# A change to a kernel

A Trainium2 kernel in Tile. Each change is traced through the code before it is run; then its result is given, and at the end why.

## The inputs

From the reference program:

~~~python
kernel_name = 'mk_adj_seq_d4_adj_256_b119c5'
~~~

The reference program's inputs, by name, type and shape:

~~~text
x: float32 [3327, 256]
adj: int32 [3327, 3327]
L0_gnn_Wt: float32 [64, 256]
L0_gnn_bt: float32 [64]
L0_gnn_Wa: float32 [1, 64]
L0_gnn_ba: float32 [1]
L0_gnn_Wp: float32 [256, 64]
L0_gnn_bp: float32 [256]
L0_gnn_gamma: float32 [256]
L0_gnn_beta: float32 [256]
L1_gnn_w_qkv: float32 [256, 768]
L1_gnn_w_proj: float32 [256, 256]
L1_gnn_b_proj: float32 [256]
L1_gnn_w1: float32 [256, 1024]
L1_gnn_b1: float32 [1024]
L1_gnn_w2: float32 [1024, 256]
L1_gnn_b2: float32 [256]
L1_gnn_g1: float32 [256]
L1_gnn_be1: float32 [256]
L1_gnn_g2: float32 [256]
L1_gnn_be2: float32 [256]
L2_gnn_w_qkv: float32 [256, 768]
L2_gnn_w_proj: float32 [256, 256]
L2_gnn_b_proj: float32 [256]
L2_gnn_w1: float32 [256, 1024]
L2_gnn_b1: float32 [1024]
L2_gnn_w2: float32 [1024, 256]
L2_gnn_b2: float32 [256]
L2_gnn_g1: float32 [256]
L2_gnn_be1: float32 [256]
L2_gnn_g2: float32 [256]
L2_gnn_be2: float32 [256]
L3_gnn_w_qkv: float32 [256, 768]
L3_gnn_w_proj: float32 [256, 256]
L3_gnn_b_proj: float32 [256]
L3_gnn_w1: float32 [256, 1024]
L3_gnn_b1: float32 [1024]
L3_gnn_w2: float32 [1024, 256]
L3_gnn_b2: float32 [256]
L3_gnn_g1: float32 [256]
L3_gnn_be1: float32 [256]
L3_gnn_g2: float32 [256]
L3_gnn_be2: float32 [256]
~~~

## The kernel

This version passes the check below. Parts that the changes do not touch are left out, as marked.

~~~python
from contextlib import ExitStack
import concourse.bass as bass
import concourse.tile as tile
from concourse import mybir
from concourse.masks import make_identity
from concourse._compat import with_exitstack
FP = mybir.dt.float32
BF = mybir.dt.bfloat16
I32 = mybir.dt.int32
AF = mybir.ActivationFunctionType
ALU = mybir.AluOpType
AX = mybir.AxisListType
PSUM = bass.MemoryType.PSUM
DRAM = bass.MemoryType.DRAM
P = 128
N = 3327
D = 256
HEADS = 8
HD = D // HEADS
FF = 1024
H0 = 64
LAYERS = (1, 2, 3)
EPS = 1e-5
NEG0 = -9000000000000000.0
DROP = -1e30
NONE_LEFT = -5e29
NB = (N + P - 1) // P
ROWS = [min(P, N - i * P) for i in range(NB)]
GROUPS = [list(range(g, min(g + 4, NB))) for g in range(0, NB, 4)]
SW = 1024
SCH = [(c, min(SW, N - c)) for c in range(0, N, SW)]
TB = 4
U32 = mybir.dt.uint32
CAPS = [40, 24, 22, 21, 20, 20, 19, 19, 18, 18, 17, 17, 17,
        16, 16, 15, 15, 15, 14, 14, 13, 13, 12, 12, 11, 10]
LMAX = CAPS[0]
NSEG = 16
SEG = NB * P // NSEG
PADDED = NB * P
KVW = {1: 528, 2: 512, 3: 512}
T1W = 2 * D + LMAX
# ... lines 42 to 47 stand in the diff
    const = ctx.enter_context(tc.tile_pool(name="const", bufs=1))
    dram = ctx.enter_context(tc.tile_pool(name="dram", bufs=1, space=DRAM))
    ps_big = ctx.enter_context(tc.tile_pool(name="ps_big", bufs=2, space=PSUM))
    ps_tr = ctx.enter_context(tc.tile_pool(name="ps_tr", bufs=2, space=PSUM))
    ps_acc = ctx.enter_context(tc.tile_pool(name="ps_acc", bufs=2, space=PSUM))
    small = ctx.enter_context(tc.tile_pool(name="small", bufs=4))
    ident = const.tile([P, P], FP, name="ident")
    make_identity(nc, ident)
    ident_bf = const.tile([P, P], BF, name="ident_bf")
    nc.vector.tensor_copy(ident_bf, ident)
    ones = const.tile([P, P], FP, name="ones")
    nc.vector.memset(ones, 1.0)
    mhalf = const.tile([P, 4], FP, name="mhalf")
    nc.vector.memset(mhalf, -0.5)
    x_sb = const.tile([P, NB, D], FP, name="x_sb")
    nc.vector.memset(x_sb[96:P, NB - 1, :], 0.0)
    mask_dr = [dram.tile([ROWS[i], N], BF, name=f"mask{i}") for i in range(NB)]
    def rsigma(mv, n, name):
        r = small.tile([P, 4], FP, tag="rsig", name=f"rsig_{name}")
        nc.gpsimd.tensor_scalar(r[:, :n], mv[:, :n, 1], EPS, None, ALU.add)
        nc.gpsimd.tensor_tensor(r[:, :n], r[:, :n], mhalf[:, :n], ALU.pow)
        return r
    def moments(views, name):
        mv = small.tile([P, 4, 2], FP, tag="mv", name=f"mv_{name}")
        for j, v in enumerate(views):
            st = small.tile([P, 6], FP, tag="st", name=f"st_{name}_{j}")
# ... lines 74 to 76 left out
    with tc.tile_pool(name="l0", bufs=1) as l0, tc.tile_pool(name="l0w", bufs=2) as l0w:
# ... lines 78 to 81 left out
        row = l0.tile([1, 3 * D + 2 * H0 + 1], FP, name="row")
        at = {}
        o = 0
        for name, n in (("gamma", D), ("beta", D), ("bp", D), ("bt", H0), ("Wa", H0), ("ba", 1)):
            src = ins[f"L0_gnn_{name}"]
            nc.sync.dma_start(row[:, o:o + n], src if len(src.shape) == 2 else src[None, :])
            at[name] = row[:, o:o + n]
# ... lines 89 to 93 left out
        pt = ps_tr.tile([P, TB, P], FP, tag="tr", name="pt_w")
        for c in range(2):
            nc.tensor.transpose(pt[:, c, :H0], wt_raw[:, c * P:(c + 1) * P], ident[:H0, :H0])
            nc.tensor.transpose(pt[:H0, 2 + c, :], wp_raw[:, c, :], ident)
        nc.vector.tensor_copy(wtT, pt[:, 0:2, :H0])
        nc.vector.tensor_copy(wpT.rearrange("h (c p) -> h c p", p=P), pt[:H0, 2:4, :])
        def over_partitions(name, n):
            t = l0.tile([P, n], FP, name=f"b_{name}")
            ps = ps_acc.tile([P, D], FP, tag="acc", name=f"pb_{name}")
            nc.tensor.matmul(ps[:, :n], ones[0:1, :], at[name], start=True, stop=True)
            nc.scalar.copy(t, ps[:, :n])
# ... lines 105 to 111 left out
        for blocks in GROUPS:
            g = blocks[0]
            gr = sum(ROWS[i] for i in blocks)
            pb = ps_big.tile([P, 2, 512], FP, tag="big", name=f"px_{g}")
            for j, i in enumerate(blocks):
                for c in range(2):
                    nc.tensor.transpose(pb[:, c, j * P:j * P + ROWS[i]],
                                        x_sb[:ROWS[i], i, c * P:(c + 1) * P],
                                        ident[:ROWS[i], :ROWS[i]])
            xT = l0w.tile([P, 2, 512], FP, tag="xT", name=f"xT_{g}")
            nc.vector.tensor_copy(xT[:, :, :gr], pb[:, :, :gr])
            for j, i in enumerate(blocks):
# ... lines 124 to 128 left out
                nc.tensor.matmul(ps[:r, :H0], ones[0:1, :r], at["bt"], start=False, stop=True)
                nc.scalar.copy(h_sb[:r, i, :H0], ps[:r, :H0])
# ... lines 131 to 137 left out
        big = [P, NB, H0]
# ... lines 139 to 146 left out
        for i in range(NB):
# ... lines 148 to 156 left out
            for k0 in range(0, NB, 8):
                ks = list(range(k0, min(k0 + 8, NB)))
                pt = ps_tr.tile([P, 8, P], BF, tag="tr", name=f"ptb_{i}_{k0}")
# ... lines 160 to 203 left out
        for i in range(NB):
            r = ROWS[i]
            pt = ps_tr.tile([P, TB, P], FP, tag="tr", name=f"ptn_{i}")
# ... lines 207 to 218 left out
    wts = ctx.enter_context(tc.tile_pool(name="wts", bufs=1))
    mkp = ctx.enter_context(tc.tile_pool(name="mkp", bufs=2))
    scp = ctx.enter_context(tc.tile_pool(name="scp", bufs=2))
    ptp = ctx.enter_context(tc.tile_pool(name="ptp", bufs=4))
    work = ctx.enter_context(tc.tile_pool(name="work", bufs=2))
# ... lines 224 to 226 left out
    def load_weights(L):
        w = {}
        def get(name):
            return ins[f"L{L}_gnn_{name}"]
        cols = work.tile([16, P], FP, tag="cols", name=f"cols_{L}")
# ... lines 232 to 240 left out
        pt = ps_tr.tile([P, TB, P], FP, tag="tr", name=f"ptc_{L}")
# ... lines 242 to 256 left out
        pb = ps_big.tile([P, 2, 512], FP, tag="big", name=f"pn_{L}_{g}")
# ... lines 258 to 264 left out
        hT = work.tile([P, 2, 512], FP, tag="hT", name=f"hT_{L}_{g}")
        norm_T(hT, pb, w["g1"], w["be1"], gr)
        for which, dst in ((0, qT), (1, kT)):
            pq = ps_big.tile([P, 2, 512], FP, tag="big", name=f"pq_{L}_{g}_{which}")
# ... lines 269 to 284 left out
    class Block:
# ... lines 286 to 292 left out
            self.den = small.tile([P, HEADS], FP, tag="den", name=f"den_{self.id}")
        def scores(self, h):
            r, i = self.r, self.i
            p0, c = (h % 4) * HD, h // 4
            S = self.S[h] = scp.tile([P, N], FP, tag="S", name=f"S_{self.id}_{h}")
            part = small.tile([P, len(SCH)], FP, tag="part", name=f"part_{self.id}_{h}")
            for n, (c0, cw) in enumerate(SCH):
                pb = ps_big.tile([P, 2, 512], FP, tag="big", name=f"ps_{self.id}_{h}_{n}")
                pb = pb.rearrange("p a b -> p (a b)")
# ... lines 302 to 314 left out
        def values(self, h):
# ... lines 316 to 318 left out
            S = self.S.pop(h)
# ... lines 320 to 324 left out
            before = None
            for n, ks in enumerate(GROUPS):
                pt = ps_tr.tile([P, TB, P], FP, tag="tr", name=f"pt_{self.id}_{h}_{n}")
# ... lines 328 to 332 left out
                for j0, j1, kr in ((0, full, P), (full, len(ks), ROWS[-1])):
                    if j1 > j0:
                        copy = nc.scalar.copy if n % 2 == 0 else nc.vector.tensor_copy
# ... lines 336 to 338 left out
                before = ks, sT
# ... lines 340 to 344 left out
        def project(self):
            r, w = self.r, self.w
            some = small.tile([P, HEADS], FP, tag="some", name=f"some_{self.id}")
# ... lines 348 to 356 left out
            pt = ps_tr.tile([P, TB, P], FP, tag="tr", name=f"pto_{self.id}")
# ... lines 358 to 365 left out
            nc.tensor.matmul(ps[:r], ones[0:1, :r], w["b_proj"], start=False, stop=True)
            xi = x_sb[:r, self.i, :]
            nc.vector.tensor_add(xi, xi, ps[:r])
        def norm(self):
# ... lines 370 to 374 left out
            pt = ps_tr.tile([P, TB, P], FP, tag="tr", name=f"ptf_{self.id}")
# ... lines 376 to 379 left out
        def up(self):
            r, w = self.r, self.w
            pb = ps_big.tile([P, 2, 512], FP, tag="big", name=f"pu_{self.id}")
            pb = pb.rearrange("p a (b c) -> p (a b) c", c=P)
            for f in range(FF // P):
                for c in range(2):
                    nc.tensor.matmul(pb[:, f, :r], w["w1"][:, c, f * P:(f + 1) * P],
                                     self.fT[:, c, :r], start=(c == 0), stop=(c == 1))
            self.gT = work.tile([P, FF // P, P], FP, tag="gT", name=f"gT_{self.id}")
            for f in range(FF // P):
                nc.scalar.activation(self.gT[:, f, :r], pb[:, f, :r], AF.Gelu_apprx_tanh,
                                     bias=w["b1"][:, f:f + 1])
        def down(self):
            r, w, i = self.r, self.w, self.i
            ps = ps_acc.tile([P, D], FP, tag="acc", name=f"pd_{self.id}")
            for f in range(FF // P):
                nc.tensor.matmul(ps[:r], self.gT[:, f, :r], w["w2"][:, f, :],
                                 start=(f == 0), stop=False)
            nc.tensor.matmul(ps[:r], ones[0:1, :r], w["b2"], start=False, stop=True)
            xi = x_sb[:r, i, :]
            nc.vector.tensor_add(xi, xi, ps[:r])
            if self.L == LAYERS[-1]:
                nc.sync.dma_start(out[i * P:i * P + r, :], xi)
    for L in LAYERS:
        w = load_weights(L)
        for blocks in GROUPS:
            qkv(L, w, blocks)
        late = []
        before = None
        for i in range(NB):
            b = Block(L, w, i)
            for h in range(HEADS):
                scores = b.scores(h)
                if before is not None:
                    pb, ph = before
                    next(scores)
                    next(scores)
                    for _ in pb.values(ph):
                        next(scores, None)
                    if late:
                        late.pop(0)()
                    if ph == HEADS - 1:
                        late = pb.rest()
                for _ in scores:
                    pass
                before = (b, h)
        b, h = before
        for _ in b.values(h):
# ... lines 428 to 431 left out
def kernel_body(ctx: ExitStack, tc: tile.TileContext, ins, out: bass.AP):
    nc = tc.nc
    keep = ctx.enter_context(tc.tile_pool(name="s_keep", bufs=1))
    dram = ctx.enter_context(tc.tile_pool(name="s_dram", bufs=1, space=DRAM))
# ... lines 436 to 443 left out
def sparse_path(ctx, tc, ins, out, dram, flag):
    nc = tc.nc
    const = ctx.enter_context(tc.tile_pool(name="s_const", bufs=1))
    small = ctx.enter_context(tc.tile_pool(name="s_small", bufs=4))
    ident = const.tile([P, P], FP, name="s_ident")
    make_identity(nc, ident)
    ident_bf = const.tile([P, P], BF, name="s_ident_bf")
    nc.vector.tensor_copy(ident_bf, ident)
    ones = const.tile([P, P], FP, name="s_ones")
    nc.vector.memset(ones, 1.0)
    ones_bf = const.tile([P, P], BF, name="s_ones_bf")
    nc.vector.memset(ones_bf, 1.0)
# ... lines 456 to 461 left out
    def rsqrt(var, n, name):
        ve, y, u, t = (small.tile([P, 4], FP, tag="rq" + k, name=f"rq{k}_{name}")[:, :n]
                       for k in "vyut")
        nc.vector.tensor_scalar(ve, var, EPS, None, ALU.add)
        nc.vector.tensor_scalar(u.bitcast(I32), ve.bitcast(I32), 1, None, ALU.logical_shift_right)
        nc.vector.tensor_scalar(y.bitcast(I32), u.bitcast(I32), -1.0, float(0x5F1FFFF9),
                                ALU.mult, ALU.add)
        nc.vector.tensor_mul(u, y, y)
        nc.vector.tensor_mul(u, u, ve)
        nc.vector.tensor_scalar(u, u, -0.703952253, 0.703952253 * 2.38924456, ALU.mult, ALU.add)
# ... lines 472 to 474 left out
        nc.vector.scalar_tensor_tensor(t, u, -10.0 / 3.0, u, ALU.add, ALU.mult)
        nc.vector.tensor_scalar(t, t, 0.375, 1.875, ALU.mult, ALU.add)
        nc.vector.tensor_mul(y, y, t)
        return y
    class Norm:
        def __init__(self, n, name):
            self.n, self.name = n, name
            self.mv = small.tile([P, 4, 2], FP, tag="mv", name=f"mv_{name}")
        def stats(self, j, v):
            st = small.tile([P, 6], FP, tag="st", name=f"st_{self.name}_{j}")
            nc.vector.bn_stats(st, v)
            nc.vector.bn_aggr(self.mv[:, j, :], st)
        def scale(self):
            n = self.n
            self.rs = rsqrt(self.mv[:, :n, 1], n, self.name)
            self.nm = small.tile([P, 4], FP, tag="nm", name=f"nm_{self.name}")
            nc.vector.scalar_tensor_tensor(self.nm[:, :n], self.mv[:, :n, 0], -1.0, self.rs,
                                           ALU.mult, ALU.mult)
        def turn(self, j, v, work, pb):
            xn = work.tile([P, D], FP, tag="xn", name=f"xn_{self.name}_{j}")
            nc.scalar.activation(xn, v, AF.Identity, bias=self.nm[:, j:j + 1],
                                 scale=self.rs[:, j:j + 1])
            for c in range(2):
                nc.tensor.transpose(pb[c][:, j * P:(j + 1) * P], xn[:, c * P:(c + 1) * P], ident)
        def out(self, dst, pb, gain, shift):
            n = self.n * P
            for c in range(2):
                nc.scalar.activation(dst[:, c, :n], pb[c][:, :n], AF.Identity,
                                     bias=shift[:, c:c + 1], scale=gain[:, c:c + 1])
# ... lines 504 to 510 stand in the diff
            nc.sync.dma_start(cols[o:o + n, :], get(L, name).rearrange("(c p) -> c p", p=P))
            at[name] = (o, n)
            o += n
        pt = ps(f"ptc{tag}_{L}")
        nc.tensor.transpose(pt[:, :o], cols[:o, :], ident[:o, :o])
        pv = pool.tile([P, 16], FP, tag="pv" + tag, name=f"pv{tag}_{L}")
        nc.scalar.copy(pv[:, :o], pt[:, :o])
        return {k: pv[:, a:a + n] for k, (a, n) in at.items()}
    def load_qkv(L, pool, ps):
        w = pool.tile([P, 2, 3 * D], FP, tag="w_qkv", name=f"s_w_qkv_{L}")
        nc.sync.dma_start(w, get(L, "w_qkv").rearrange("(c p) n -> p c n", p=P))
        return {"w_qkv": w, **gains(L, ("g1", "be1"), pool, ps, "a")}
    with tc.tile_pool(name="a", bufs=1) as a, tc.tile_pool(name="aw", bufs=2) as aw, \
            tc.tile_pool(name="a_tp", bufs=2, space=PSUM) as a_tp, \
            tc.tile_pool(name="a_ps", bufs=3, space=PSUM) as a_ps, \
            tc.tile_pool(name="a_acc", bufs=1, space=PSUM) as a_acc:
        def bank(name):
            return a_ps.tile([P, 512], FP, tag="bank", name=name)
        seg_i = a.tile([P, SEG], I32, name="seg_i")
        nc.gpsimd.iota(seg_i, pattern=[[1, SEG]], base=1, channel_multiplier=0)
        seg1 = a.tile([P, SEG], BF, name="seg1")
# ... lines 532 to 540 left out
        tri = a.tile([P, P], BF, name="tri")
# ... lines 542 to 561 left out
        row = a.tile([1, nrow], FP, name="s_row")
        o = 0
        for name, n in (("gamma", D), ("beta", D), ("bp", D), ("bt", H0), ("Wa", H0), ("ba", 1)):
            src = ins[f"L0_gnn_{name}"]
            nc.sync.dma_start(row[:, o:o + n], src if len(src.shape) == 2 else src[None, :])
# ... lines 567 to 571 left out
        nd = LMAX + 1
        deg = a.tile([P, NB], FP, name="deg")
        nc.vector.memset(deg, 0.0)
        lists = a.tile([P, NB, LMAX], FP, name="lists")
        OH = a.tile([P, NB, nd], BF, name="OH")
        rest_tri = a.tile([P, P], BF, name="rest_tri")
        nc.vector.tensor_sub(rest_tri, ones_bf, tri)
        places = a_acc.tile([P, 512], FP, tag="places", name="places")
        class Block:
            def __init__(self, i):
                self.i, self.r = i, ROWS[i]
            def load(self):
# ... lines 584 to 587 left out
                self.abf = aw.tile([P, PADDED], BF, tag="abf", bufs=3, name=f"s_abf_{i}")
# ... lines 589 to 592 left out
            def turn(self, aT):
                i = self.i
                for k0 in range(0, NB, 7):
                    ks = list(range(k0, min(k0 + 7, NB)))
                    pt = a_tp.tile([P, 8, P], BF, tag="tp", name=f"s_ptb_{i}_{k0}")
                    for m, k in enumerate(ks):
                        nc.tensor.transpose(pt[:, m, :], self.abf[:, k * P:(k + 1) * P], ident_bf)
                    nc.scalar.copy(aT[:, k0:k0 + len(ks), :], pt[:, :len(ks), :])
# ... lines 601 to 608 left out
            def list(self):
                i, cand = self.i, self.cand
                tmp = aw.tile([P, NSEG, 8], FP, tag="ctmp", name=f"ctmp_{i}")
                nc.vector.scalar_tensor_tensor(tmp, cand, 0.0, off, ALU.is_gt, ALU.mult)
                nc.vector.tensor_add(tmp, cand, tmp)
                c2 = tmp.rearrange("p a b -> p (a b)")
                for k in range(0, LMAX, 8):
                    top = lists[:, i, k:k + 8]
                    nc.vector.max(out=top, in_=c2)
                    if k + 8 < LMAX:
                        nc.vector.match_replace(out=c2, in_to_replace=top, in_values=c2,
                                                imm_value=0.0)
        def setup():
            wtT = a.tile([P, 2, H0], FP, name="s_wtT")
            S.wpT = a.tile([H0, D], FP, name="s_wpT")
            pt, pt2 = bank("s_pt_w"), bank("s_pt_w2")
# ... lines 625 to 631 left out
            for c0 in range(0, nrow, 512):
                cw = min(512, nrow - c0)
                pb = bank(f"s_pb_row_{c0}")
# ... lines 635 to 644 left out
            def x_turn(g):
                blocks = GROUPS[g]
                xT = aw.tile([P, 2, 512], FP, tag="hT", name=f"s_xT_{g}")
                for c in range(2):
                    pb = bank(f"s_px_{g}_{c}")
# ... lines 650 to 682 left out
            S.fold = a.tile([P, H0], FP, name="s_fold")
# ... lines 684 to 690 left out
            S.hsum = a.tile([P, H0], FP, name="s_hsum")
# ... lines 692 to 697 left out
        class Group:
# ... lines 699 to 702 left out
                self.pc = a_acc.tile([P, 512], FP, tag="den", name=f"s_pc_{g}")
            def sums(self, half, aT):
                c0 = half * 2 * P
                for k in range(NB):
                    r = ROWS[k]
                    nc.tensor.matmul(self.pa[:, c0:c0 + 2 * P], S.hs[:r, k, :P], aT[:r, k, :],
                                     start=(k == 0), stop=(k == NB - 1))
                    nc.tensor.matmul(self.pc[:H0 + 1, c0:c0 + 2 * P], S.hs[:r, k, P:], aT[:r, k, :],
                                     start=(k == 0), stop=(k == NB - 1))
            def steps(self):
# ... lines 713 to 715 left out
            def copy(self):
                g, w = self.g, self.n * P
                self.sa = aw.tile([P, 512], FP, tag="sa", bufs=1, name=f"s_sa_{g}")
                self.sc = aw.tile([H0 + 1, 512], FP, tag="sc", bufs=1, name=f"s_sc_{g}")
                nc.scalar.copy(self.sa[:, :w], self.pa[:, :w])
                nc.scalar.copy(self.sc[:, :w], self.pc[:H0 + 1, :w])
            def back(self):
                g, n, b0 = self.g, self.n, self.blocks[0]
                pb = bank(f"s_pback_{g}").rearrange("p (b d) -> p b d", d=P)
                for j in range(n):
                    nc.tensor.matmul(pb[:, j, :H0 + 1], self.sc[:, j * P:(j + 1) * P],
                                     ident[:H0 + 1, :H0 + 1], start=True, stop=False)
                    nc.tensor.matmul(pb[:, j, :H0], self.sa[:, j * P:(j + 1) * P], S.fold,
                                     start=False, stop=True)
                self.acc = aw.tile([P, 4, H0 + 1], FP, tag="acc", bufs=1, name=f"s_acc_{g}")
                nc.scalar.copy(self.acc[:, :n, :], pb[:, :n, :H0 + 1])
# ... lines 732 to 770 left out
            def mix(self):
                g, n, b0, acc = self.g, self.n, self.blocks[0], self.acc
# ... lines 773 to 787 left out
            def project(self):
                g, n = self.g, self.n
                pt = bank(f"s_ptn_{g}")
# ... lines 791 to 803 left out
            def add(self):
                b0 = self.blocks[0]
                self.n0 = Norm(self.n, f"l0_{self.g}")
                for k, ps in enumerate(self.ps):
                    xg = x_sb[:, b0 + 2 * k:b0 + 2 * k + 2, :]
                    nc.vector.tensor_add(xg, xg, ps)
                for j, i in enumerate(self.blocks):
                    self.n0.stats(j, x_sb[:, i, :])
                self.n0.scale()
            def norm(self):
# ... lines 814 to 824 left out
            def turn1(self):
                g = self.g
                self.hT = aw.tile([P, 2, 512], FP, tag="hT", name=f"s_hT_{g}")
                pb = [bank(f"s_pn_{g}_{c}") for c in range(2)]
# ... lines 829 to 831 left out
            def qkv(self, j0):
                if j0 == 0:
                    self.ql = aw.tile([P, 4, D + LMAX], FP, tag="ql", name=f"ql_{self.g}")
                for j in range(j0, min(j0 + 2, self.n)):
                    i = self.blocks[j]
                    pk, pq = bank(f"s_pk_{i}"), bank(f"s_pq_{i}")
                    for ps, c0, c1 in ((pk, D, 3 * D), (pq, 0, D)):
                        for c in range(2):
                            nc.tensor.matmul(ps[:, :c1 - c0], self.hT[:, c, j * P:(j + 1) * P],
                                             S.w1["w_qkv"][:, c, c0:c1],
                                             start=(c == 0), stop=(c == 1))
                    kvr = aw.tile([P, 2 * D], FP, tag="kvr", name=f"s_kvr_{i}")
                    nc.scalar.copy(kvr, pk)
                    nc.scalar.mul(self.ql[:, j, :D], pq[:, :D], -HD ** -0.5)
                    nc.scalar.dma_start(kv[1][1 + i * P:1 + (i + 1) * P, :2 * D], kvr)
            def store(self):
                n, b0 = self.n, self.blocks[0]
                nc.vector.tensor_copy(self.ql[:, :n, D:].bitcast(I32), lists[:, b0:b0 + n, :])
                rows = t1[b0 * P:(b0 + n) * P, :].rearrange("(b p) c -> p b c", p=P)
                nc.scalar.dma_start(rows[:, :, :D], x_sb[:, b0:b0 + n, :])
                nc.scalar.dma_start(rows[:, :, D:], self.ql[:, :n, :])
# ... lines 853 to 855 left out
        groups = [Group(g) for g in range(len(GROUPS))]
        blk = [Block(i) for i in range(NB)]
        pairs = {}
        def some(n):
            for _ in range(n):
                if late:
                    late.pop(0)()
        def turn(i):
            if i % 2 == 0:
                pairs[i // 2] = aw.tile([P, NB, 2 * P], BF, tag="aT", name=f"s_aT_{i}")
            c0 = i % 2 * P
            blk[i].turn(pairs[i // 2][:, :, c0:c0 + P])
        def sums(i):
            groups[i // 4].sums(i % 4 // 2, pairs.pop(i // 2))
            if i % 4 == 3 or i == NB - 1:
                late.extend(groups[i // 4].steps())
        blk[0].load()
        for i in range(NB):
# ... lines 874 to 879 left out
            elif i % 2 == 0:
                sums(i - 1)
            k = 1 if i < NB - 2 else 2
            some(k)
            blk[i].candidates()
            some(k)
            blk[i].list()
            some(k)
        sums(NB - 1)
        some(3)
        before = a.tile([P, nd], FP, name="before")
        nc.vector.tensor_copy(before, places[:, :nd])
# ... lines 892 to 894 left out
        nc.vector.tensor_copy(more[0][:, :nd - 1], before[:, 1:])
# ... lines 896 to 902 left out
        nc.vector.tensor_mul(t, OH, more[:, None, :].to_broadcast([P, NB, nd]))
        r2 = a.tile([P, NB], FP, name="r2")
        nc.vector.tensor_reduce(r2, t, AX.X, ALU.add)
        nc.vector.tensor_add(rank, rank, r2)
        some(2)
        wide = a.tile([P, NB, KVW[1] - 2 * D], FP, name="wide")
        nc.vector.tensor_copy(wide, rank[:, :, None].to_broadcast(list(wide.shape)))
        nc.scalar.dma_start(kv[1][1:, 2 * D:].rearrange("(b p) c -> p b c", p=P), wide)
        some(1)
        hib = aw.tile([P, NB, NB], BF, tag="abf", bufs=3, name="hib")
        lim = a.tile([P, NB], FP, name="lim")
        nc.vector.tensor_scalar(lim, num[:, :NB], 1.0, float(P), ALU.add, ALU.mult)
        rank_b = rank[:, :, None].to_broadcast([P, NB, NB])
        nc.vector.tensor_tensor(hib, rank_b, lim[:, None, :].to_broadcast([P, NB, NB]), ALU.is_ge)
        hi = a.tile([P, NB], FP, name="hi")
        nc.vector.tensor_reduce(hi, hib, AX.X, ALU.add)
        lo = a.tile([P, NB], BF, name="lo")
        nc.vector.scalar_tensor_tensor(lo, hi, -float(P), rank, ALU.mult, ALU.add)
        num_bf = a.tile([P, P], BF, name="num_bf")
        nc.vector.tensor_copy(num_bf, num)
        some(1)
        oh_lo = aw.tile([P, NB, P], BF, tag="v", name="oh_lo")
        nc.vector.tensor_tensor(oh_lo, num_bf[:, None, :].to_broadcast([P, NB, P]),
                                lo[:, :, None].to_broadcast([P, NB, P]), ALU.is_equal)
        ids = aw.tile([P, NB, 2, NB], BF, tag="abf", bufs=3, name="ids")
        nc.vector.tensor_tensor(hib, num[:, None, :NB].to_broadcast([P, NB, NB]),
                                hi[:, :, None].to_broadcast([P, NB, NB]), ALU.is_equal)
        nc.vector.tensor_mul(ids[:, :, 0, :], hib, num[:, :NB, None].to_broadcast([P, NB, NB]))
        nc.vector.tensor_scalar(ids[:, :, 1, :], hib, part, None, ALU.mult)
        pp = bank("pp_perm")
# ... lines 933 to 938 left out
        nc.vector.scalar_tensor_tensor(pf[:, :NB], pf[:, :NB], float(P), pf[:, NB:],
                                       ALU.mult, ALU.add)
        nc.vector.tensor_copy(perm, pf[:, :NB])
        some(len(late))
        full = aw.tile([P, NB, LMAX], FP, tag="v", name="full")
        nc.vector.tensor_scalar(full, lists, 0.0, None, ALU.is_gt)
        cnt = a.tile([P, NB], FP, name="cnt")
        nc.vector.tensor_reduce(cnt, full, AX.X, ALU.add)
        bad = a.tile([P, NB], FP, name="bad")
        nc.vector.tensor_tensor(bad, deg, cnt, ALU.not_equal)
        worst = const.tile([P, 1 + nd], FP, name="worst")
        nc.vector.memset(worst, 0.0)
        nc.vector.tensor_reduce(worst[:, 0:1], bad, AX.X, ALU.add)
        first = [min([b for b in range(NB) if CAPS[b] <= d], default=NB) for d in range(nd)]
        top = a.tile([1, nd], FP, name="top")
        d = 0
        while d < nd:
            e = d
            while e < nd and first[e] == first[d]:
                e += 1
            nc.vector.memset(top[:, d:e], float(P * first[d]))
            d = e
        nc.vector.tensor_tensor(worst[0:1, 1:], more[0:1, :], top, ALU.is_gt)
        nc.vector.tensor_scalar(worst[0:1, 1:2], before[0:1, 0:1], 1.0, None, ALU.is_gt)
    big = ctx.enter_context(tc.tile_pool(name="b1", bufs=1))
    wts = ctx.enter_context(tc.tile_pool(name="b_wts", bufs=1))
    ring = ctx.enter_context(tc.tile_pool(name="b_ring", bufs=NBUF))
# ... lines 966 to 1007 stand in the diff
            t = t[:, :GS * W].rearrange("p (s c) -> p s c", c=W)
            for s in range(n):
                k = 2 * D + s0 + s
                nc.gpsimd.indirect_dma_start(
                    out=t[:, s, :], out_offset=None, in_=kv[L],
                    in_offset=bass.IndirectOffsetOnAxis(ap=t2[:, b, k:k + 1].bitcast(U32), axis=0))
            self.tiles[b, s0] = t
        def scores(self, b, s0):
            L, S = self.L, CAPS[b]
# ... lines 1017 to 1106 stand in the diff
                    for e in range(2):
# ... lines 1108 to 1125 stand in the diff
                    c["n1"].stats(j, x[j])
            def qkv(j):
                b = blocks[j]
                pk, pq = c["pk", j], c["pq", j] = bank(f"pk_{L}_{b}"), bank(f"pq_{L}_{b}")
                for ps, c0, c1 in ((pk, D, 3 * D), (pq, 0, D)):
                    for e in range(2):
                        nc.tensor.matmul(ps[:, :c1 - c0], c["hT"][:, e, j * P:(j + 1) * P],
                                         nxt["w_qkv"][:, e, c0:c1], start=(e == 0), stop=(e == 1))
            def keep(j):
                b = blocks[j]
                kvr = work.tile([P, 2 * D], FP, tag="kvr", name=f"kvr_{L}_{b}")
                nc.scalar.copy(kvr, c["pk", j])
                nc.scalar.mul(t2[:, b, D:2 * D], c["pq", j][:, :D], -HD ** -0.5)
                nc.scalar.dma_start(kv[L + 1][b * P:(b + 1) * P, :], kvr)
            def store(j):
                b = blocks[j]
                r = ROWS[b]
# ... lines 1143 to 1164 stand in the diff
                        after.append(lambda j=j: qkv(j + 1))
# ... lines 1166 to 1193 stand in the diff
    for L in LAYERS:
        nxt = load_qkv(L + 1, wts, bank) if L < LAYERS[-1] else None
        Layer(L, w, nxt).run()
        if nxt is not None:
            w = load_rest(L + 1)
    total = const.tile([P, 1], FP, name="total")
    nc.vector.tensor_scalar(least, least, 1e30, None, ALU.is_gt)
    nc.vector.tensor_reduce(total, least, AX.X, ALU.add)
    nc.vector.tensor_add(worst[:, 0:1], worst[:, 0:1], total)
    pw = bank("pw_flag")
    nw = worst.shape[1]
    nc.tensor.matmul(pw[:, :nw], ones, worst, start=True, stop=True)
    nc.vector.tensor_reduce(total[0:1, :], pw[0:1, :nw], AX.X, ALU.add)
    nc.vector.tensor_scalar(total[0:1, :], total[0:1, :], 0.0, None, ALU.is_gt)
    nc.vector.tensor_copy(flag, total[0:1, :])
_L0 = ["Wt", "bt", "Wa", "ba", "Wp", "bp", "gamma", "beta"]
_LN = ["w_qkv", "w_proj", "b_proj", "w1", "b1", "w2", "b2", "g1", "be1", "g2", "be2"]
_INS = ["x", "adj"] + [f"L0_gnn_{n}" for n in _L0] + [f"L{i}_gnn_{n}" for i in (1, 2, 3) for n in _LN]
def kernel(**inputs):
# ... lines 1213 to 1228 left out
~~~

## The check

Each version is built for the chip and then run in the instruction-level simulator with its race detector on. The run must end, and the outputs must be finite and agree with the reference within bounds. A version can fail by a data race, a semaphore race, a deadlock, NaN or inf, wrong values, a read of memory that it has not written, or a refusal by the build. The simulator fills memory that was never written with NaN and refuses most reads of bytes that still belong to an earlier tile. Tile gives a tile its slot at its first write; tiles of one tag take their slots in the order in which the code first writes them, while other ready work may be reordered; a deadlock over slots is found when the kernel is built.

## Change 1, to the kernel above

~~~diff
--- before.py
+++ after.py
@@ -42,6 +42,7 @@
 GS = 4
 NBUF = 10
 CB = 4
+FAR = 2.0 ** 100
 @with_exitstack
 def general_path(ctx: ExitStack, tc: tile.TileContext, ins, out: bass.AP):
     nc = tc.nc
@@ -504,7 +505,7 @@
     def get(L, name):
         return ins[f"L{L}_gnn_{name}"]
     def gains(L, names, pool, ps, tag):
-        cols = pool.tile([16, P], FP, tag="cols" + tag, name=f"cols{tag}_{L}")
+        cols = pool.tile([16, P], FP, tag="cols", name=f"cols{tag}_{L}")
         o, at = 0, {}
         for name in names:
             n = get(L, name).shape[0] // P
@@ -966,42 +967,59 @@
     work = ctx.enter_context(tc.tile_pool(name="b_work", bufs=2))
     one = ctx.enter_context(tc.tile_pool(name="b_one", bufs=1))
     ps_o = ctx.enter_context(tc.tile_pool(name="b_ps_o", bufs=2, space=PSUM))
-    ps_b = ctx.enter_context(tc.tile_pool(name="b_ps_b", bufs=6, space=PSUM))
+    ps_y = ctx.enter_context(tc.tile_pool(name="b_ps_y", bufs=2, space=PSUM))
+    ps_b = ctx.enter_context(tc.tile_pool(name="b_ps_b", bufs=4, space=PSUM))
     t2 = big.tile([P, NB, T1W], FP, name="t2")
-    pad = big.tile([P, NB, LMAX], FP, name="pad")
+    pad = big.tile([P, NB, LMAX], BF, name="pad")
     least = big.tile([P, HEADS], FP, name="least")
     nc.vector.memset(least, 0.0)
+    bp3 = big.tile([96, D], BF, name="bp3")
+    nc.vector.memset(bp3, 0.0)
     def bank(name):
         return ps_b.tile([P, 512], FP, tag="b", name=name)
     def load_rest(L):
-        w = gains(L, ("g2", "be2", "b1"), wts, bank, "b")
+        w = gains(L, ("g2", "be2", "b1", "b2"), wts, bank, "b")
         for name, c, n in (("w_proj", 2, D), ("w1", 2, FF), ("w2", 8, D)):
             w[name] = wts.tile([P, c, n], FP, tag=name, name=f"s_{name}_{L}")
             nc.sync.dma_start(w[name], get(L, name).rearrange("(c p) n -> p c n", p=P))
-        w["row"] = wts.tile([1, 2 * D], FP, tag="row", name=f"s_row_{L}")
-        for k, name in enumerate(("b_proj", "b2")):
-            nc.sync.dma_start(w["row"][:, k * D:(k + 1) * D], get(L, name)[None, :])
+        room = work.tile([P, 2 * D], FP, tag="kvr", name=f"s_row_{L}")
+        row, part3 = room[:96, :D], room[:96, D:D + D // 2].bitcast(BF)
+        nc.vector.memset(row, 0.0)
+        for p in (0, 32, 64):
+            nc.sync.dma_start(row[p:p + 1, :], get(L, "b_proj")[None, :])
+        for p in (0, 32, 64):
+            nc.vector.tensor_copy(part3, row)
+            nc.vector.tensor_copy(bp3[p:p + 1, :], part3[p:p + 1, :])
+            if p < 64:
+                nc.vector.tensor_sub(row, row, part3)
         return w
     def gather_rows(b):
         nc.gpsimd.indirect_dma_start(
             out=t2[:, b, :], out_offset=None, in_=t1,
             in_offset=bass.IndirectOffsetOnAxis(ap=perm[:, b:b + 1].bitcast(U32), axis=0))
+    ORDER = list(range(NB - 1, -1, -1))
+    CHUNK = {}
+    for k, b in enumerate(ORDER):
+        first = k // CB * CB
+        CHUNK[b] = ORDER[first:first + CB]
+    slots = {b: [(b, s) for s in range(0, CAPS[b], GS)] for b in ORDER}
     class Layer:
         def __init__(self, L, w, nxt):
             self.L, self.w, self.nxt = L, w, nxt
-            self.groups = [(b, s) for b in range(NB) for s in range(0, CAPS[b], GS)]
+            self.groups = [g for b in ORDER for g in slots[b]]
             self.issued = 0
-            self.tiles = {}
+            self.tiles, self.sc, self.po = {}, {}, {}
             self.rows = 0
             self.short, self.long = [], []
+            self.rate = self.credit = 0.0
         def issue(self):
             if self.issued == len(self.groups):
                 return
             L, W = self.L, KVW[self.L]
             b, s0 = self.groups[self.issued]
             self.issued += 1
-            while L == 1 and self.rows < min(NB, b + 3):
-                gather_rows(self.rows)
+            while L == 1 and self.rows < min(NB, ORDER.index(b) + 3):
+                gather_rows(ORDER[self.rows])
                 self.rows += 1
             n = min(GS, CAPS[b] - s0)
             t = ring.tile([P, GS * KVW[1]], FP, tag="kv", name=f"kv_{L}_{b}_{s0}")
@@ -1017,90 +1035,108 @@
             n = min(GS, S - s0)
             t = self.tiles[b, s0]
             if s0 == 0:
-                self.sc = work.tile([P, LMAX, HEADS], FP, tag="sc", name=f"sc_{L}_{b}")
+                self.sc[b] = work.tile([P, LMAX, HEADS], FP, tag="sc", name=f"sc_{L}_{b}")
                 if L == 1:
                     nc.vector.tensor_scalar(pad[:, b, :S],
                                             t2[:, b, 2 * D:2 * D + S].bitcast(I32),
-                                            0.0, -DROP, ALU.is_equal, ALU.mult)
+                                            0.0, FAR, ALU.is_equal, ALU.mult)
             k = t[:, :n, :D]
             nc.vector.tensor_mul(k, k, t2[:, b, None, D:2 * D].to_broadcast([P, n, D]))
-            nc.vector.tensor_reduce(self.sc[:, s0:s0 + n, :],
+            nc.vector.tensor_reduce(self.sc[b][:, s0:s0 + n, :],
                                     k.rearrange("p s (h d) -> p s h d", d=HD), AX.X, ALU.add)
             if L == 1:
                 nc.scalar.copy(t2[:, b, 2 * D + s0:2 * D + s0 + n].bitcast(I32), t[:, :n, 2 * D])
         def softmax(self, b):
             L, S = self.L, CAPS[b]
-            sc = self.sc[:, :S, :]
+            sc = self.sc[b][:, :S, :]
             mx = small.tile([P, 1], FP, tag="mx", name=f"mx_{L}_{b}")
             nc.vector.tensor_tensor_reduce(
-                sc, sc, pad[:, b, :S, None].to_broadcast([P, S, HEADS]), 1.0, -DROP,
+                sc, sc, pad[:, b, :S, None].to_broadcast([P, S, HEADS]), 1.0, FAR,
                 ALU.add, ALU.min, mx)
             nc.scalar.activation(sc, sc, AF.Exp, bias=mx, scale=-1.0)
+        def weights(self, b):
+            L, S = self.L, CAPS[b]
+            sc = self.sc[b][:, :S, :]
+            den = small.tile([P, HEADS], FP, tag="den", name=f"den_{L}_{b}")
+            nc.vector.tensor_reduce(den, sc.rearrange("p s h -> p h s"), AX.X, ALU.add)
+            nc.vector.reciprocal(den, den)
+            nc.vector.tensor_mul(sc, sc, den[:, None, :].to_broadcast([P, S, HEADS]))
+            nc.vector.tensor_max(least, least, den)
         def values(self, b, s0):
             L, S = self.L, CAPS[b]
             n = min(GS, S - s0)
             t = self.tiles.pop((b, s0))
             if s0 == 0:
-                self.po = ps_o.tile([P, 512], FP, tag="o", name=f"po_{L}_{b}")
+                self.po[b] = ps_o.tile([P, 512], FP, tag="o", name=f"po_{L}_{b}")
             v = t[:, :n, D:2 * D].rearrange("p s (h d) -> p s h d", d=HD)
-            nc.vector.tensor_mul(v, v, self.sc[:, s0:s0 + n, :, None].to_broadcast([P, n, HEADS, HD]))
-            for s in range(n):
-                nc.tensor.matmul(self.po[:, :D], ident, t[:, s, D:2 * D],
-                                 start=(s0 + s == 0), stop=(s0 + s == S - 1))
+            vw = work.tile([P, GS * D], FP, tag="vw", bufs=3, name=f"vw_{L}_{b}_{s0}")
+            nc.vector.tensor_mul(
+                vw[:, :n * D].rearrange("p (s h d) -> p s h d", h=HEADS, d=HD), v,
+                self.sc[b][:, s0:s0 + n, :, None].to_broadcast([P, n, HEADS, HD]))
+            for s in range(0, n, 2):
+                m = min(2, n - s) * D
+                nc.tensor.matmul(self.po[b][:, :m], ident, vw[:, s * D:s * D + m],
+                                 start=(s0 + s == 0), stop=(s0 + s + 2 >= S),
+                                 skip_group_check=True)
             self.issue()
-        def sums(self, b):
-            L, S = self.L, CAPS[b]
-            den = small.tile([P, HEADS], FP, tag="den", name=f"den_{L}_{b}")
-            nc.vector.tensor_reduce(den, self.sc[:, :S, :].rearrange("p s h -> p h s"),
-                                    AX.X, ALU.add)
-            nc.vector.reciprocal(den, den)
-            nc.vector.tensor_max(least, least, den)
-            self.short += self.block(b, self.po, den)
-        def block(self, b, po, den):
+            if s0 + GS >= S:
+                self.short += self.block(b)
+        def block(self, b):
             L, w, c = self.L, self.w, {}
             x = t2[:, b, :D]
-            if b % CB == 0:
-                self.n2 = Norm(min(CB, NB - b), f"f{L}_{b}")
+            chunk = CHUNK[b]
+            if b == chunk[0]:
+                self.n2 = Norm(len(chunk), f"f{L}_{b}")
             n2 = self.n2
-            def mean():
-                c["o"] = work.tile([P, D], FP, tag="o", name=f"o_{L}_{b}")
-                nc.vector.tensor_mul(c["o"].rearrange("p (h d) -> p h d", d=HD),
-                                     po[:, :D].rearrange("p (h d) -> p h d", d=HD),
-                                     den[:, :, None].to_broadcast([P, HEADS, HD]))
+            po = self.po.pop(b)
+            def copy():
+                c["o"] = work.tile([P, 2 * D], FP, tag="o", name=f"o_{L}_{b}")
+                nc.scalar.copy(c["o"], po)
             def turn():
                 pt = bank(f"pto_{L}_{b}")
                 for k in range(2):
-                    nc.tensor.transpose(pt[:, k * P:(k + 1) * P], c["o"][:, k * P:(k + 1) * P], ident)
+                    for h in range(2):
+                        k0 = h * D + k * P
+                        nc.tensor.matmul(pt[:, k * P:(k + 1) * P], c["o"][:, k0:k0 + P], ident,
+                                         start=(h == 0), stop=(h == 1))
                 c["oT"] = work.tile([P, 2 * P], FP, tag="oT", name=f"oT_{L}_{b}")
                 nc.scalar.copy(c["oT"], pt[:, :2 * P])
             def project():
                 ps = c["ps"] = bank(f"ppr_{L}_{b}")
-                nc.tensor.matmul(ps[:, :D], ones[0:1, :], w["row"][:, :D], start=True, stop=False)
+                nc.tensor.matmul(ps[:, :D], ones_bf[:96, :], bp3, start=True, stop=False)
                 for k in range(2):
                     nc.tensor.matmul(ps[:, :D], c["oT"][:, k * P:(k + 1) * P], w["w_proj"][:, k, :],
                                      start=False, stop=(k == 1))
             def add():
                 nc.vector.tensor_add(x, x, c["ps"][:, :D])
-                n2.stats(b % CB, x)
-                if b % CB == CB - 1 or b == NB - 1:
-                    self.long += self.chunk(b // CB * CB, n2)
-            return [mean, turn, project, add]
-        def chunk(self, b0, n2):
+                n2.stats(chunk.index(b), x)
+                if b == chunk[-1]:
+                    self.long += self.chunk(chunk, n2)
+                    at = ORDER.index(b) + 1
+                    turns = sum(len(slots[i]) + 1 for i in ORDER[at:at + CB])
+                    self.rate = len(self.long) / max(turns, 1)
+            return [copy, turn, project, add]
+        def chunk(self, blocks, n2):
             L, w, nxt = self.L, self.w, self.nxt
-            blocks = list(range(b0, min(b0 + CB, NB)))
             n = len(blocks) * P
+            b0 = blocks[0]
             x = [t2[:, b, :D] for b in blocks]
+            js = range(len(blocks))
             c = {}
-            def turn(norm, tag):
-                c[tag] = [bank(f"p{tag}_{L}_{b0}_{k}") for k in range(2)]
-                for j in range(len(blocks)):
-                    norm.turn(j, x[j], work, c[tag])
-            def to_hT(norm, tag, gain, shift):
-                c["hT"] = one.tile([P, 2, CB * P], FP, tag="hT", name=f"{tag}T_{L}_{b0}")
-                norm.out(c["hT"], c[tag], gain, shift)
+            def both(*fs):
+                return lambda: [f() for f in fs]
+            def turns(key, tag):
+                def turn(j):
+                    if j == 0:
+                        c[tag] = [bank(f"p{tag}_{L}_{b0}_{k}") for k in range(2)]
+                    c[key].turn(j, x[j], work, c[tag])
+                return [both(*(lambda j=j: turn(j) for j in js[k:k + 2])) for k in js[::2]]
+            def cols(tag):
+                return one.tile([P, 2, CB * P], FP, tag="hT", name=f"{tag}T_{L}_{b0}")
+            def to_hT(key, tag, gain, shift):
+                c["hT"] = cols(tag)
+                c[key].out(c["hT"], c[tag], gain, shift)
             def up(f0):
-                if f0 == 0:
-                    c["gT"] = one.tile([P, FF // P, CB * P], FP, tag="gT", name=f"gT_{L}_{b0}")
                 c["pu"] = [bank(f"pu_{L}_{b0}_{f}") for f in (f0, f0 + 1)]
                 for k in range(2):
                     f = f0 + k
@@ -1108,18 +1144,35 @@
                         nc.tensor.matmul(c["pu"][k][:, :n], w["w1"][:, e, f * P:(f + 1) * P],
                                          c["hT"][:, e, :n], start=(e == 0), stop=(e == 1))
             def gelu(f0):
+                g = c["gT", f0] = work.tile([P, 2, CB * P], FP, tag="gT", name=f"gT_{L}_{b0}_{f0}")
                 for k in range(2):
                     f = f0 + k
-                    nc.scalar.activation(c["gT"][:, f, :n], c["pu"][k][:, :n], AF.Gelu_apprx_tanh,
+                    nc.scalar.activation(g[:, k, :n], c["pu"][k][:, :n], AF.Gelu_apprx_tanh,
                                          bias=w["b1"][:, f:f + 1])
-            def down(j):
-                ps = c["pd", j] = bank(f"pd_{L}_{b0}_{j}")
-                nc.tensor.matmul(ps[:, :D], ones[0:1, :], w["row"][:, D:], start=True, stop=False)
-                for f in range(FF // P):
-                    nc.tensor.matmul(ps[:, :D], c["gT"][:, f, j * P:(j + 1) * P], w["w2"][:, f, :],
-                                     start=False, stop=(f == FF // P - 1))
+            def down(f0):
+                if f0 == 0:
+                    c["py"] = [ps_y.tile([P, 512], FP, tag="y", name=f"py_{L}_{b0}_{k}")
+                               for k in range(2)]
+                g = c.pop(("gT", f0))
+                for k in range(2):
+                    for e in range(2):
+                        f = f0 + k
+                        nc.tensor.matmul(c["py"][e][:, :n], w["w2"][:, f, e * P:(e + 1) * P],
+                                         g[:, k, :n], start=(f == 0), stop=(f == FF // P - 1))
+            def shift():
+                c["yT"] = cols("y")
+                for e in range(2):
+                    nc.scalar.activation(c["yT"][:, e, :n], c["py"][e][:, :n], AF.Identity,
+                                         bias=w["b2"][:, e:e + 1])
+            def back(j0):
+                pb = c["pd", j0] = bank(f"pd_{L}_{b0}_{j0}")
+                for j in js[j0:j0 + 2]:
+                    for e in range(2):
+                        k = (j - j0) * D + e * P
+                        nc.tensor.transpose(pb[:, k:k + P], c["yT"][:, e, j * P:(j + 1) * P], ident)
             def add(j):
-                nc.vector.tensor_add(x[j], x[j], c["pd", j][:, :D])
+                k = j % 2 * D
+                nc.vector.tensor_add(x[j], x[j], c["pd", j // 2 * 2][:, k:k + D])
                 if nxt is not None:
                     if j == 0:
                         c["n1"] = Norm(len(blocks), f"n{L}_{b0}")
@@ -1143,22 +1196,18 @@
                 nc.gpsimd.indirect_dma_start(
                     out=out, in_=t2[:r, b, :D], in_offset=None,
                     out_offset=bass.IndirectOffsetOnAxis(ap=perm[:r, b:b + 1].bitcast(U32), axis=0))
-            def both(*fs):
-                return lambda: [f() for f in fs]
-            js = range(len(blocks))
-            steps = [n2.scale, lambda: turn(n2, "f"), lambda: to_hT(n2, "f", w["g2"], w["be2"]),
-                     lambda: up(0)]
-            for f in (2, 4, 6):
-                steps.append(both(lambda f=f: gelu(f - 2), lambda f=f: up(f)))
-            steps += [lambda: gelu(6), lambda: down(0)]
-            for j in js:
-                after = [lambda j=j: add(j)]
-                if j + 1 < len(blocks):
-                    after.insert(0, lambda j=j: down(j + 1))
-                steps.append(both(*after))
+            c["n2"] = n2
+            steps = [n2.scale, *turns("n2", "f"), lambda: to_hT("n2", "f", w["g2"], w["be2"]),
+                     lambda: up(0), both(lambda: gelu(0), lambda: up(2)),
+                     both(lambda: gelu(2), lambda: down(0)), lambda: up(4),
+                     both(lambda: gelu(4), lambda: down(2)), lambda: up(6),
+                     both(lambda: gelu(6), lambda: down(4)), lambda: down(6), shift, lambda: back(0)]
+            if len(blocks) > 2:
+                steps.append(lambda: back(2))
+            steps += [lambda j=j: add(j) for j in js]
             if nxt is not None:
-                steps += [lambda: c["n1"].scale(), lambda: turn(c["n1"], "n"),
-                          lambda: to_hT(c["n1"], "n", nxt["g1"], nxt["be1"]), lambda: qkv(0)]
+                steps += [lambda: c["n1"].scale(), *turns("n1", "n"),
+                          lambda: to_hT("n1", "n", nxt["g1"], nxt["be1"]), lambda: qkv(0)]
                 for j in js:
                     after = [lambda j=j: keep(j)]
                     if j + 1 < len(blocks):
@@ -1166,28 +1215,35 @@
                     steps.append(both(*after))
             else:
                 for j in js:
-                    steps += [lambda: None, lambda j=j: store(j)]
+                    steps += [lambda j=j: store(j)]
             return steps
         def some(self):
             if self.short:
                 self.short.pop(0)()
-            for _ in range(1 if len(self.long) < 12 else 2):
+            self.credit = min(self.credit + self.rate, 4.0)
+            while self.credit >= 1.0:
+                self.credit -= 1.0
                 if self.long:
                     self.long.pop(0)()
         def run(self):
             for _ in range(NBUF):
                 self.issue()
-            for b in range(NB):
-                starts = list(range(0, CAPS[b], GS))
-                for s in starts:
-                    self.scores(b, s)
+            before = []
+            for b in ORDER + [None]:
+                now = slots[b] if b is not None else []
+                for k in range(max(len(now), len(before))):
+                    if k < len(now):
+                        self.scores(*now[k])
+                    if k == 0 and before:
+                        self.weights(before[0][0])
+                    if k < len(before):
+                        self.values(*before[k])
                     self.some()
-                self.softmax(b)
-                if self.long:
-                    self.long.pop(0)()
-                for s in starts:
-                    self.values(b, s)
-                self.sums(b)
+                if b is not None:
+                    self.softmax(b)
+                    self.some()
+                before = now
+            self.rate = 1.0
             while self.short or self.long:
                 self.some()
     w = load_rest(1)
~~~

### Trace

1. Hunks, in order.
- `FAR = 2.0 ** 100`, a new constant.
- `gains`: both callers now share tag "cols", [16, P].
- PSUM pools: `ps_y` (2 banks) added, `ps_b` cut from 6 to 4.
- `pad` becomes BF; `bp3` [96, D] BF is new.
- `load_rest`: b2 becomes columns; b_proj is split into three bf16 rows through a "kvr" tile.
- `ORDER` reverses the blocks, with `CHUNK` and `slots` lists.
- `scores`/`softmax`/`weights`/`values`: `self.sc` and `self.po` become dicts, `vw` gets 3 slots, matmuls are 512 wide.
- `block`: copy of both halves, transposing accumulate, `bp3` matmul.
- `chunk`: down is transposed into `py`, gT becomes pairs, `back` turns the result.
- `some`/`run`: credit rate; values of one block interleave with scores of the next.

2. Ring: can `scores` want a tile not yet issued? Ten are issued first, then one per `values`. With O groups before the block and lb groups in `before`, `scores(now[k])` needs index O+k, while 10 + O - lb + min(k, lb) are issued. First pair: blocks 25 and 24, lb=3, k=0: 3 < 10. Middle: block 11 (5 groups) after block 12 (5), k=4: O+4 against O+9 issued. Last: block 0 with 10 groups after block 1 with 6, k=9: O+9 < O+10. It holds by one. Each new gather follows the `values` whose pop frees a tile, and the matmuls now read `vw`, so a ring slot is freed by the vector multiply alone.

3. Layer 1 gathers: `gather_rows(ORDER[self.rows])` runs while rows < index+3, so blocks 25, 24 and 23 come before block 25's list is used as an index. `pad` is formed at s0 == 0 from `t2[:, b, 2 * D:2 * D + S]`, before `nc.scalar.copy` overwrites list entries with ranks. The order is kept.

4. `sc`, 2 slots: `scores(b, 0)` takes one while the previous block still reads its own. The k loop runs to `max(len(now), len(before))`, so all old values are in code before a third is written. `softmax` precedes `weights`, called at k == 0 before the first `values`. Normalising before the sum gives the same mean.

5. `FAR`: 2^100 is exact in bf16, about 1.27e30. Padded scores become 2^100 in fp32, and `min` starts at FAR. Exp of mx - 2^100 is 0, with no inf. bf16 against fp32 inputs is legal for the vector engine, which converts streams to fp32.

6. `values`: S=21: the last group has n=1, m=256, stop since 20+2 >= 21. S=19: group 16 has n=3; s=0 gives 18 >= 19 false, s=2 stops with m=256. S=10: s0=8, n=2, stops. The first matmul always covers 512 columns, because CAPS is at least 10, so `start` writes the whole bank and later narrower ones add. The Trainium skill gives 512 fp32 as one bank, which this fills exactly. The upper half may get no stop, but `skip_group_check=True` is passed, and the skill says the last flag has no effect on hardware.

7. `turn` in `block`: `c["o"][:, k0:k0 + P]` as stationary against `ident` gives its transpose; h=0 and h=1 add the even and odd slots. Group k=1 starts after k=0 has stopped, so clearing bits harms nothing.

8. `bp3`: `row` is zeroed, then rows 0, 32 and 64 take b_proj by DMA. p=0: `part3` is the rounded row, `bp3[0]` takes it, `row` loses it. p=32 takes the residue, p=64 the third part. All start partitions are multiples of 32. The 96-row matmul against `ones_bf[:96, :]` sums the three parts; other rows were set to zero. `part3` occupies fp32 columns 256 to 383, apart from `row`, and is written before it is read. The rewrite for L+1 follows `Layer.run`, and the tile dependency orders it after the readers.

9. b2: g2, be2, b1, b2 make 2+2+8+2 = 14 columns, within 16. The shared "cols" slot is freed by its transpose before the next load is coded.

10. Banks: 2+2+4 = 8. Could four slots of "b" jam? Layer 3 has 23 steps over 26 turns before blocks 5..2, so four steps take about five calls, while another block's pt comes six or more later. No more than four are live at once in the code's order, so nothing cycles.

11. `gT`, 2 slots: gelu(4) needs pair 0, read by down(0) one step earlier; gelu(6) needs pair 2, read by down(2). `py` accumulates f=0..7 in order in its own banks, then `shift` reads. `yT` takes the single "hT" slot after up(6) is the last reader; the "n" hT comes after both `back` calls.

12. `back`/`add`: j=3: bank pd2, columns 256..511, matching `k = j % 2 * D`. The final chunk [1, 0] skips back(2). n1 is made in add(0) and looked up by key later. The last `add` has turns 0, so `max(turns, 1)` guards the division, and the drain ends.

13. SBUF, bytes per partition. big: 57408+2080+32+512 = 60032. wts: 6144+2048+8192+8192+512+128 = 25216. ring: 10*8448 = 84480. work: sc 2560, vw 12288, o 4096, oT 2048, xn 2048, kvr 4096, gT 8192 = 35328. one: 4096. Subtotal 209152. small, nine tags of 4 x 32: 1152. Printed constants are about 1800. The sum is near 212100 against about 208 KiB. The left-out constant lines decide the last few hundred bytes. Net growth is 2016.

14. Corrected reading of step 13: the total cannot be closed, only shown to fit by what is printed; perm and perhaps other constants are hidden. The cuts to `pad`, "cols" and the row tile offset part of the growth.

15. Weighing: no ordering, value or slot fault was found. The riskiest access is the gather at block 0, k=9, closed by `for _ in range(NBUF)` plus `self.issue()` at the end of `values`. The chief remaining risk is a refusal for space, next the size-changing `bitcast(BF)`. The forecast is a pass.

Verdict before the run: it passes the check (chance of passing: 78 in 100).

### Result

The version passed the check. It also gave the right result on a Trainium2 chip.

## Why change 1 passed

A near version produced NaN or inf:

~~~text
NonfiniteError: den_1_25_4826 has 80 nonfinite elements, 0.78125%
~~~

From that version to this one:

~~~diff
--- before.py
+++ after.py
@@ -43,4 +43,5 @@
 NBUF = 10
 CB = 4
+FAR = 2.0 ** 100
 @with_exitstack
 def general_path(ctx: ExitStack, tc: tile.TileContext, ins, out: bass.AP):
@@ -1039,5 +1040,5 @@
                     nc.vector.tensor_scalar(pad[:, b, :S],
                                             t2[:, b, 2 * D:2 * D + S].bitcast(I32),
-                                            0.0, -DROP, ALU.is_equal, ALU.mult)
+                                            0.0, FAR, ALU.is_equal, ALU.mult)
             k = t[:, :n, :D]
             nc.vector.tensor_mul(k, k, t2[:, b, None, D:2 * D].to_broadcast([P, n, D]))
@@ -1051,5 +1052,5 @@
             mx = small.tile([P, 1], FP, tag="mx", name=f"mx_{L}_{b}")
             nc.vector.tensor_tensor_reduce(
-                sc, sc, pad[:, b, :S, None].to_broadcast([P, S, HEADS]), 1.0, -DROP,
+                sc, sc, pad[:, b, :S, None].to_broadcast([P, S, HEADS]), 1.0, FAR,
                 ALU.add, ALU.min, mx)
             nc.scalar.activation(sc, sc, AF.Exp, bias=mx, scale=-1.0)
~~~

The tightest place is a row whose slots are all padding. `pad` is now BF, while the `min` in `tensor_tensor_reduce` starts from an fp32 immediate. The code's rule: the value stored in `pad` must not exceed that start value.

In the near version both were `-DROP`, 1e30. Since 1e30 is about 1.57772 × 2^99, bf16 rounds it up to 1.578125 × 2^99, about 1.00026e30. In an all-padding row every score is that number, small scores being lost in the add, yet `mx` stays at 1e30. The exponent is about -2.6e26, each exp is 0, the sum is 0 and `nc.vector.reciprocal(den, den)` gives inf.

The message fits one row: 80 elements are 1 partition × 10 slots × 8 heads, and 0.78125% is 80 of 128 × 10 × 8 = 10240. That likely is the broadcast read of `den` in `weights` for block 25, the first of `ORDER`; 26 × 128 - 3327 leaves one spare row.

`FAR = 2.0 ** 100` is exact in both formats, so score equals `mx`, exp is 1 and the sum is 10. The earlier kernel kept `pad` in FP, so its two copies of 1e30 agreed.

The trace in hindsight. Step 5 came nearest: it notes that 2^100 is exact in bf16, but never tests a row with padding only. Its "Exp of mx - 2^100 is 0" is false there: `mx` is 2^100 and exp is 1, which keeps `den` finite. Step 11's "one step earlier" is false: `up(4)` stands between, so `down(0)` is two steps before `gelu(4)`. Step 15 named the ring at block 0 as riskiest; step 2's count of O+9 against O+10 recounts correctly, but the near version broke elsewhere. Step 2's "freed by the vector multiply alone" is not true of layer 1, where `nc.scalar.copy` in `scores` also reads the ring tile; that copy is coded before `values`, so no harm follows. Steps 13 and 14 rested on left-out constants; their printed subtotal, 209152, and growth, 2016, recount, and the pass settles the space doubt and the `bitcast(BF)` doubt.

To carry over. When a mask tile is narrowed to bf16 but the reduction still starts from an fp32 immediate of the same constant, round the constant by hand and follow a row with every slot masked through the max or min, exp, sum and reciprocal.
